# A change to a kernel

A Trainium2 kernel in Tile for eight cores. Each change is traced through the code before it is run; then its result is given, and at the end why.

## The inputs

From the reference program:

~~~python
kernel_name = 'mk_adj_ffn_d1_adj_r2_e0c368'
~~~

The reference program's inputs, by name, type and shape, before any split over the cores:

~~~text
x: bfloat16 [128, 64, 128]
adj: bfloat16 [64, 64]
L0_gnn_W1: bfloat16 [256, 128]
L0_gnn_b1: bfloat16 [256]
L0_gnn_g1: bfloat16 [256]
L0_gnn_be1: bfloat16 [256]
L0_gnn_W2: bfloat16 [128, 256]
L0_gnn_b2: bfloat16 [128]
L0_gnn_g2: bfloat16 [128]
L0_gnn_be2: bfloat16 [128]
L0_ffn_router_w: bfloat16 [8, 128]
L0_ffn_w1: bfloat16 [8, 341, 128]
L0_ffn_w2: bfloat16 [8, 128, 341]
L0_ffn_w3: bfloat16 [8, 341, 128]
~~~

## The kernel

This version passes the check below. Parts that the changes do not touch are left out, as marked.

~~~python
import concourse.bass as bass
import concourse.tile as tile
from concourse import mybir
from concourse.libnrt import PhysicalAddress, fabric_of
from concourse.replica_groups import get_dma_mask_from_physical, logical_to_physical_core_id
BF = mybir.dt.bfloat16
F32 = mybir.dt.float32
AF = mybir.ActivationFunctionType
ALU = mybir.AluOpType
AX = mybir.AxisListType
ET = mybir.EngineType
EPS = 1e-5
TOK = 1024
NT = 8
E, H, C = 8, 341, 128
T, Q = 11, 31
# ... lines 17 to 22 stand in the diff
    nc = tc.nc
    with (
        tc.sbuf_pool(name="const", bufs=1) as cp,
        tc.sbuf_pool(name="act", bufs=4) as wp,
        tc.psum_pool(name="ps", bufs=1) as pp,
        tc.manual_schedule(engines={ET.PE, ET.Activation, ET.DVE, ET.Pool, ET.SP}),
    ):
        body(tc, nc, ins, outs[0], cp, wp, pp)
def body(tc, nc, ins, out, cp, wp, pp):
    V, S, G, PE = nc.vector, nc.scalar, nc.gpsimd, nc.tensor
    group = [list(range(8))]
    def sb(shape, dt, name, pool=cp, **kw):
        return pool.tile(shape, dt, name=name, **kw)
    def psum(name, tag, dt):
        return pp.tile([128, 512 if dt is F32 else 1024], dt, name=name, tag=tag, bufs={"g": 6, "w": 1, "d": 1}[tag])
    def psg(name, dt=F32):
        return psum(name, "g", dt)
    def psw(name, dt=F32):
        return psum(name, "w", dt)
    def psd(name, dt=F32):
        return psum(name, "d", dt)
    x_tok = sb([128, NT, C], BF, "x_tok")
    adj = sb([128, 64], BF, "adj")
    xr = ins["x"].rearrange("b n c -> (b n) c").rearrange("(t p) c -> p t c", p=128)
    w1n = sb([128, 2, 128], BF, "w1n")
    w2n = sb([128, 256], BF, "w2n")
    rwn = sb([8, 128], BF, "rwn")
    bn = sb([128, 6], BF, "bn")
    nat = {nm: sb([KP, NG, T * C], BF, nm + "nat") for nm in ("w1", "w3")}
    nat["w2"] = sb([C, E, H], BF, "w2nat")
    for t in (0, 2):
        nc.sync.dma_start(out=x_tok[:, t:t + 2, :], in_=xr[:, t:t + 2, :])
    nc.sync.dma_start(out=w1n[:], in_=ins["L0_gnn_W1"].rearrange("(j p) c -> p j c", p=128))
    for t in (4, 6):
        nc.sync.dma_start(out=x_tok[:, t:t + 2, :], in_=xr[:, t:t + 2, :])
    nc.sync.dma_start(out=w2n[:], in_=ins["L0_gnn_W2"][:, :])
    nc.sync.dma_start(out=rwn[:], in_=ins["L0_ffn_router_w"][:, :])
    for nm in ("w1", "w3"):
        nc.sync.dma_start(
            out=nat[nm][:],
            in_=ins["L0_ffn_" + nm].rearrange("e h c -> (e h c)").rearrange("(g p f) -> p g f", g=NG, p=KP))
    rank = nc.sync.partition_id()
    epsc = sb([128, 1], F32, "epsc")
    V.memset(epsc[:], EPS)
    warm = sb([128, 1], F32, "warm")
    S.activation(warm[:], epsc[:], AF.Sqrt)
    ones_f = sb([128, 128], F32, "ones_f")
    id_f = sb([128, 128], F32, "id_f")
    id2 = sb([64, 2, 64], F32, "id2")
    a64 = sb([64, 2, 64], F32, "a64")
    mhalf = sb([128, 4], F32, "mhalf")
    V.memset(mhalf[:], -0.5)
    G.memset(ones_f[:], 1.0)
    G.affine_select(out=id_f[:], in_=ones_f[:], compare_op=ALU.is_equal, fill=0.0, base=0,
                    pattern=[[-1, 128]], channel_multiplier=1)
    G.dma_start(out=adj[:], in_=ins["adj"][:, :].unsqueeze(0).to_broadcast([2, 64, 64]))
    G.dma_start(out=bn[:, 0:2], in_=ins["L0_gnn_g1"].rearrange("(j p) -> p j", p=128))
    G.dma_start(out=bn[:, 2:4], in_=ins["L0_gnn_be1"].rearrange("(j p) -> p j", p=128))
    jmat = sb([128, 1], BF, "jmat")
    V.memset(jmat[:], 1.0 / C)
    ident = sb([128, 128], BF, "ident")
    V.tensor_copy(ident[:], id_f[:])
    offd = sb([128, 64], BF, "offd")
    for pb in (slice(0, 64), slice(64, 128)):
        V.tensor_scalar(offd[pb, :], id_f[pb, pb], -1.0, 1.0, ALU.mult, ALU.add)
    cmat = sb([128, 128], BF, "cmat")
    V.tensor_scalar(cmat[:], id_f[:], -1.0 / C, None, ALU.add)
    def keep_warm(ps, n):
        for _ in range(n):
            PE.matmul(ps[:, 0:128], lhsT=ident[:], rhs=ident[:], start=True, stop=True)
    idle0 = psw("idle0")
    keep_warm(idle0, 13)
    twice = lambda m: m.unsqueeze(1).to_broadcast([64, 2, 64])
    flat = lambda m: m.rearrange("p a b -> p (a b)")
    V.tensor_copy(id2[:], twice(id_f[0:64, 0:64]))
    dg = psg("dg")
    st = sb([128, NT, 6], F32, "st")
    mv = sb([128, NT, 2], F32, "mv")
    rstd = sb([128, NT], F32, "rstd")
    xTn = sb([128, 2, 512], BF, "xTn")
    w1T = sb([128, 256], BF, "w1T_gnn")
    w1c = sb([128, 256], BF, "w1c")
    w2T = sb([128, 264], BF, "w2T_gnn")
    gs = sb([128, NT, 256], BF, "gs")
# ... lines 107 to 116 left out
    def ln_sqrt(hf):
        sl = slice(4 * hf, 4 * hf + 4)
        S.activation(rstd[:, sl], mv[:, sl, 1], AF.Sqrt, bias=epsc[:, 0:1], scale=1.0)
    def ln_rec(hf):
        sl = slice(4 * hf, 4 * hf + 4)
        V.reciprocal(rstd[:, sl], rstd[:, sl])
    xT_ps = [psd("xT_ps0", BF), psg("xT_ps1", BF)]
    def x_trans(ts):
        for t in ts:
            PE.transpose(xT_ps[t // 4][:, t % 4 * 128:(t % 4 + 1) * 128], x_tok[:, t, :], ident[:])
    g_ps = {}
    def lin1(t):
        if t % 2 == 0:
            g_ps[t] = psg(f"g{t}")
        g = g_ps[t // 2 * 2][:, (t % 2) * 256:(t % 2) * 256 + 256]
        g_ps[t, 0] = g
        PE.matmul(g, lhsT=xTn[:, t // 4, (t % 4) * 128:(t % 4 + 1) * 128], rhs=w1c[:], start=True, stop=True)
    def lin1_out(t, eng):
        if eng is S:
            S.activation(gs[:, t, :], g_ps[t, 0], AF.Identity, scale=rstd[:, t:t + 1])
        else:
            eng.tensor_scalar(gs[:, t, :], g_ps[t, 0], rstd[:, t:t + 1], None, ALU.mult)
    x_trans(range(4))
    keep_warm(idle0, 1)
    wt_ps = psg("wt_ps", BF)
    for j in range(2):
        PE.transpose(wt_ps[:, j * 128:(j + 1) * 128], w1n[:, j, :], ident[:])
    keep_warm(idle0, 2)
    x_trans(range(4, 6))
    S.copy(xTn[:, 0, :], xT_ps[0][:, 0:512])
    for t in range(4):
        ln_stats(t)
    G.tensor_tensor(a64[:], twice(adj[0:64, :]), id2[:], ALU.add)
    for t in range(4):
        ln_aggr(t)
    ln_sqrt(0)
    V.scalar_tensor_tensor(junk[:], adj[:], 1.0, offd[:], ALU.mult, ALU.mult, accum_out=rsum[:])
    PE.matmul(dg[:, 0:1], lhsT=flat(a64[:]), rhs=ones_f[0:64, 0:1], start=True, stop=True)
    S.copy(w1T[:], wt_ps[:, 0:256])
    S.activation(dinv[:], dg[:, 0:1], AF.Sqrt, bias=rsum[:, 0:1], scale=1.0)
    ln_stats(4)
    ln_rec(0)
    for t in (5, 6):
        ln_stats(t)
    w1c_ps = psg("w1c_ps")
    PE.matmul(w1c_ps[:, 0:256], lhsT=cmat[:], rhs=w1T[:], start=True, stop=True)
    S.copy(w1c[:], w1c_ps[:, 0:256])
    x_trans(range(6, 8))
    keep_warm(psg("idle1"), 2)
    V.reciprocal(dinv[:], dinv[:])
    V.tensor_scalar(ahs[:, 1, :], a64[:, 0, :], dinv[0:64, 0:1], None, ALU.mult)
    ln_stats(7)
    for t in range(4, 8):
        ln_aggr(t)
    for t in range(4):
        lin1(t)
    ahT_ps = psw("ahT_ps")
    for b in range(2):
        PE.matmul(ahT_ps[:, 64 * b:64 * b + 64], lhsT=flat(ahs[:, 1 - b:3 - b, :]), rhs=id_f[0:64, 0:64],
                  start=True, stop=True)
    S.copy(xTn[:, 1, :], xT_ps[1][:, 0:512])
    lin1_out(0, S)
    lin1_out(1, S)
    lin1_out(2, V)
    lin1_out(3, V)
    ln_sqrt(1)
    S.activation(ahT[:], ahT_ps[:, 0:128], AF.Identity, scale=dinv[:, 0:1])
    S.dma_start(out=nat["w2"][:], in_=ins["L0_ffn_w2"].rearrange("e c h -> c e h"))
    ln_rec(1)
    for t in range(4, 8):
        lin1(t)
    for j in range(2):
        PE.transpose(wt_ps[:, 256 + j * 128:256 + (j + 1) * 128], w2n[:, j * 128:(j + 1) * 128], ident[:])
    PE.transpose(wt_ps[:, 512:520], rwn[:], ident[0:8, 0:8])
    for t in range(4, 8):
        lin1_out(t, S)
    S.copy(w2T[:], wt_ps[:, 256:520])
    h_ps = [[None, None], [None, None]]
    st1 = sb([128, 2, 2, 6], F32, "st1")
    for nh in range(2):
        for j in range(2):
            p = psg(f"h{j}{nh}")
            for t in range(4):
                PE.matmul(p[:, t * 128:(t + 1) * 128], lhsT=gs[:, 4 * nh + t, j * 128:(j + 1) * 128], rhs=ahT[:],
                          start=True, stop=True)
            V.bn_stats(st1[:, j, nh, :], p[:])
            h_ps[j][nh] = p
    G.dma_start(out=bn[:, 4:5], in_=ins["L0_gnn_g2"].rearrange("(j p) -> p j", p=128))
    G.dma_start(out=bn[:, 5:6], in_=ins["L0_gnn_be2"].rearrange("(j p) -> p j", p=128))
    xT = sb([128, 2, 512], BF, "xT")
    def reorder(eng, dst, src, **kw):
        d = dst.rearrange("c (a b p) -> c a p b", a=2, b=2)
        s = src.rearrange("c (a p b) -> c a p b", a=2, b=2)
        if kw:
# ... lines 211 to 229 stand in the diff
        with tc.collective(replica_groups=group, shared_outs=[rcv[:]], sems=1, stream=name) as cc:
            inc = cc.remote_dma_broadcast_einops(rcv[:], src, remote_sem=cc.sems[0], repeat="R p f -> S p R f")
            cc.wait_inc(cc.sems[0], inc, acquire=[rcv[:]])
        return rcv
    for hf in range(2):
        G.tensor_copy(xT[:, hf, :].rearrange("c (a b p) -> c a p b", a=2, b=2),
# ... lines 236 to 267 stand in the diff
    gm1 = sb([128, 2], F32, "gm1")
    bi1 = sb([128, 2], F32, "bi1")
    nbe1 = sb([128, 1], F32, "nbe1")
    V.tensor_scalar(nbe1[:], bnf[:, 3:4], -1.0, None, ALU.mult)
    for j in range(2):
        V.bn_aggr(mv1[:, j, :], r1[:, :, 12 * j:12 * j + 12])
    S.activation(sd1[:], mv1[:, :, 1], AF.Sqrt, bias=epsc[:, 0:1], scale=1.0)
    V.tensor_tensor(gm1[:], mv1[:, :, 0], bnf[:, 0:2], ALU.mult)
    V.scalar_tensor_tensor(bi1[:, 0:1], sd1[:, 0:1], bnf[:, 2:3], gm1[:, 0:1], ALU.mult, ALU.subtract)
    V.scalar_tensor_tensor(bi1[:, 1:2], sd1[:, 1:2], nbe1[:, 0:1], gm1[:, 1:2], ALU.mult, ALU.add)
    V.reciprocal(rs1[:], sd1[:])
# ... lines 279 to 285 stand in the diff
        S.activation(u[:, 0, sl], h_ps[0][nh][:], AF.Relu, bias=bi1[:, 0:1], scale=bnf[:, 0:1])
        V.tensor_scalar(u[:, 1, sl], h_ps[1][nh][:], bnf[:, 1:2], bi1[:, 1:2], ALU.mult, ALU.max)
    ob = sb([128, 2, 512], BF, "ob")
    st2 = sb([128, 2, 6], F32, "st2")
    mvl = sb([128, 2], F32, "mvl")
    nml = sb([128, 1], F32, "nml")
    o_ps = []
    for nh in range(2):
        p = psg(f"o{nh}")
        for j in range(2):
            PE.matmul(p[:], lhsT=w2s[:, j, :],
                      rhs=u[:, j, nh * 512:(nh + 1) * 512], start=(j == 0), stop=(j == 1))
        V.bn_stats(st2[:, nh, :], p[:])
# ... lines 299 to 323 stand in the diff
    s2 = sb([128, 1], F32, "s2")
    dmg = sb([128, 1], F32, "dmg")
# ... lines 326 to 334 stand in the diff
    V.scalar_tensor_tensor(dmg[:], mvl[:, 0:1], mv2[:, 0:1], bnf[:, 4:5], ALU.subtract, ALU.mult)
    V.reciprocal(rs2[:], sd2[:])
    V.scalar_tensor_tensor(t2b[:], dmg[:], rs2[:, 0:1], bnf[:, 5:6], ALU.mult, ALU.add)
    V.tensor_scalar(cms[:], cmg[:], rs2[:, 0:1], None, ALU.mult)
# ... lines 339 to 463 stand in the diff
    orow = out.rearrange("b n c -> (b n) c").rearrange("(r h a p b) c -> h a p r (b c)", r=8, h=2, a=2, b=2)
    def evac(hf, a0, a1):
        S.copy(yo[hf][:, a0 * 256:a1 * 256], y[hf][a0][:, 0:(a1 - a0) * 256])
    def send(cc, pieces):
        for arm in tc.SwitchCoreId([ET.Pool], n=128):
            r = arm.logical % 8
            dst = PhysicalAddress.from_phys(logical_to_physical_core_id(rank0(arm)))
            for k, hf, a0, a1 in pieces:
                cs = slice(a0 * 256, a1 * 256)
                g = gath[:, :, hf, cs]
                if r == 0:
                    if k == 0:
                        cc.wait_entry_barrier(synchronizes=[gath[:]])
                    cc.wait_inc(cc.sems[k], sum(
                        get_dma_mask_from_physical(logical_to_physical_core_id(arm.logical + q),
                                                   arm.pa.phys).bit_count() for q in range(1, 8)), acquire=[g])
                else:
                    cc.remote_dma(g[:, r, :], yo[hf][:, cs], remote_sem=cc.sems[k], pid=dst.pnc, routing_id=dst.rid,
                                  dma_engine_mask=get_dma_mask_from_physical(arm.pa.phys, dst.phys))
        pairs = [(hf, a, slice(a * 256, (a + 1) * 256)) for _, hf, a0, a1 in pieces for a in range(a0, a1)]
        with tc.If(rank == 0):
            for hf, a, ca in pairs:
# ... lines 486 to 593 stand in the diff
~~~

## The check

Each version is built for the chip and then run in the instruction-level simulator with its race detector on. The run must end, and the outputs must be finite and agree with the reference within bounds. A version can fail by a data race, a semaphore race, a deadlock, NaN or inf, wrong values, a read of memory that it has not written, or a refusal by the build. The simulator fills memory that was never written with NaN and refuses most reads of bytes that still belong to an earlier tile. Tile gives a tile its slot at its first write; tiles of one tag take their slots in the order in which the code first writes them, while other ready work may be reordered; a deadlock over slots is found when the kernel is built. The race detector takes semaphore waits and drains, with what follows from them, as order. Queue order serves between TensorE's matmuls and transposes, except in the row-tile case below; on another engine it does not order a compute instruction's write after an earlier compute instruction's read, whatever the distance. It also counts as data races, when nothing orders them, two engines on one PSUM bank and 32-partition quadrant, reads included; two matmuls from different row tiles of one tiling mode into one bank and quadrant; and two Pool instructions in which different Q7 cores both read or both write the same 16 partitions, the cores being counted from each operand's start partition. A wait on an engine's compute instruction covers its earlier compute instructions. Most reads of SBUF or PSUM bytes last written under another tensor's name are refused, padding included.

## Change 1, to the kernel above

~~~diff
--- before.py
+++ after.py
@@ -17,6 +17,8 @@
 NG = 2
 KP = 124
 NCH = NG * T
+HU = 114
+CAP = 64
 def input_shard_spec():
     return {"x": (("core_a", "core_b", "hbm"), None, None)}
 def kernel(tc, ins, outs):
@@ -211,19 +213,36 @@
             eng.activation(d, s, AF.Identity, **kw)
         else:
             eng.copy(d, s)
-    wT = {"w1": sb([128, NCH, KP], BF, "w1T"), "w3": sb([128, NCH, KP], BF, "w3T"), "w2": sb([KP, NCH, C], BF, "w2T")}
-    def wtrans(nm, j0, ps):
+    wT = {nm: sb([128, E, 3 * HU], BF, nm + "T") for nm in ("w1", "w3")}
+    w2p = sb([C, E, 3 * HU], BF, "w2p")
+    w2x = sb([HU, 3 * E, C], BF, "w2x")
+    for m in (wT["w1"], wT["w3"], w2p):
+        G.memset(m[:, :, H:], 0.0)
+    def wtrans(nm, j0):
+        ps = {0: psg, 16: psd, 8: psw}[j0](f"tp{nm}{j0}", BF)
         n = min(8, NCH - j0)
-        w, rows = (C, KP) if nm == "w2" else (KP, 128)
         for i in range(n):
             g, t = divmod(j0 + i, T)
-            if nm == "w2":
-                PE.transpose(ps[0:KP, i * w:(i + 1) * w], w2p[:, j0 + i, :, :].rearrange("c e q -> c (e q)"), ident[:])
-            else:
-                PE.transpose(ps[:, i * w:(i + 1) * w], nat[nm][:, g, t * C:(t + 1) * C], ident[0:KP, 0:KP])
-        def evac(eng, a=0, b=n):
-            d = wT[nm][:, j0 + a:j0 + b, :].rearrange("p a b -> p (a b)")
-            (S.copy if eng is S else V.tensor_copy)(d, ps[0:rows, a * w:b * w])
+            PE.transpose(ps[:, i * KP:(i + 1) * KP], nat[nm][:, g, t * C:(t + 1) * C], ident[0:KP, 0:KP])
+        def evac(eng):
+            for g in range(NG):
+                a, b = max(j0, g * T), min(j0 + n, g * T + T)
+                if a < b:
+                    d = wT[nm][:, 4 * g:4 * g + 4, (a - g * T) * Q:(b - g * T) * Q]
+                    (S.copy if eng is S else V.tensor_copy)(
+                        d.rearrange("c e (t q) -> c t e q", q=Q),
+                        ps[:, (a - j0) * KP:(b - j0) * KP].rearrange("c (t e q) -> c t e q", e=4, q=Q))
+        return evac
+    def w2_perm(e0, e1):
+        G.tensor_copy(w2p[:, e0:e1, 0:H].rearrange("c e (t q) -> c e t q", q=Q),
+                      nat["w2"][:, e0:e1, :].rearrange("c e (q t) -> c e t q", t=T))
+    def w2_trans(b, ps):
+        for i in range(8):
+            e, k = divmod(8 * b + i, 3)
+            PE.transpose(ps[0:HU, i * C:(i + 1) * C], w2p[:, e, k * HU:(k + 1) * HU], ident[:])
+        def evac(eng, a=0, z=8):
+            (S.copy if eng is S else V.tensor_copy)(
+                w2x[:, 8 * b + a:8 * b + z, :].rearrange("p a b -> p (a b)"), ps[0:HU, a * C:z * C])
         return evac
     def exchange(src, n, name):
         rcv = sb([128, 8, n], F32, name)
@@ -236,32 +255,33 @@
                       xTn[:, hf, :].rearrange("c (a p b) -> c a p b", a=2, b=2))
     rwc_ps = psw("rwc_ps")
     PE.matmul(rwc_ps[:, 0:8], lhsT=cmat[:], rhs=w2T[:, 256:264], start=True, stop=True)
-    rwf = sb([128, 8], F32, "rwf")
-    rwb = sb([128, 2, 8], BF, "rwb")
-    S.copy(rwf[:], rwc_ps[:, 0:8])
+    rwf = sb([128, 16], F32, "rwf")
+    rwb = sb([128, 2, 16], BF, "rwb")
+    S.copy(rwf[:, 0:8], rwc_ps[:, 0:8])
     r1 = exchange(st1[:].rearrange("p a b c -> p (a b c)"), 24, "bn1")
-    sel = sb([32, 32, Q], BF, "sel")
-    wtrans("w1", 0, psg("tp0", BF))(S)
-    ev = wtrans("w1", 16, psd("tp2", BF))
-    ev1 = wtrans("w1", 8, psw("tp1", BF))
+    G.tensor_copy(rwf[:, 8:16:2], rwf[:, 1:8:2])
+    G.tensor_copy(rwf[:, 9:16:2], rwf[:, 0:8:2])
+    wtrans("w1", 0)(S)
+    ev = wtrans("w1", 16)
+    ev1 = wtrans("w1", 8)
     ev1(S)
     ev(V)
-    ev3 = [wtrans("w3", 0, psd("tp3", BF)), wtrans("w3", 16, psg("tp5", BF)), wtrans("w3", 8, psw("tp4", BF))]
+    ev3 = [wtrans("w3", 0), wtrans("w3", 16), wtrans("w3", 8)]
     keep_warm(psg("idle3"), 8)
-    V.tensor_copy(rwb[:, 0, :], rwf[:])
     bnf = sb([128, 6], F32, "bnf")
     V.tensor_copy(bnf[:], bn[:])
+    V.tensor_copy(rwb[:, 0, :], rwf[:])
     V.tensor_tensor(rwb[:, 1, :], rwf[:], rwb[:, 0, :], ALU.subtract)
-    w2p = sb([C, NCH, 4, Q], BF, "w2p")
-    def w2_perm(j0, j1):
-        g, t0 = divmod(j0, T)
-        G.tensor_copy(w2p[:, j0:j1, :, :], nat["w2"][:, 4 * g:4 * g + 4, :]
-                      .rearrange("c e (q t) -> c t e q", t=T)[:, t0:t0 + j1 - j0, :, :])
     cmg = sb([128, 128], F32, "cmg")
-    rwg = sb([128, 8], F32, "rwg")
+    rwg = sb([128, 16], F32, "rwg")
     G.tensor_scalar(cmg[:], cmat[:], bnf[:, 4:5], 1.0, ALU.mult, ALU.mult)
     G.tensor_scalar(rwg[:], rwf[:], bnf[:, 4:5], 1.0, ALU.mult, ALU.mult)
-    w2_perm(0, 5)
+    upto = sb([128, 128], BF, "upto")
+    iot = sb([128, 2, CAP], BF, "iot")
+    G.affine_select(out=upto[:], in_=ones_f[:], compare_op=ALU.is_ge, fill=0.0, base=0,
+                    pattern=[[1, 128]], channel_multiplier=-1)
+    G.iota(iot[:], pattern=[[CAP, 2], [1, CAP]], base=1, channel_multiplier=0, allow_small_or_imprecise_dtypes=True)
+    w2_perm(0, 3)
     mv1 = sb([128, 2, 2], F32, "mv1")
     sd1 = sb([128, 2], F32, "sd1")
     rs1 = sb([128, 2], F32, "rs1")
@@ -279,7 +299,7 @@
     w2s = sb([128, 2, 128], BF, "w2s")
     for j in range(2):
         G.tensor_scalar(w2s[:, j, :], w2T[:, j * 128:(j + 1) * 128], rs1[:, j:j + 1], 1.0, ALU.mult, ALU.mult)
-    w2_perm(5, 11)
+    w2_perm(3, 5)
     u = sb([128, 2, TOK], BF, "u")
     for nh in range(2):
         sl = slice(nh * 512, (nh + 1) * 512)
@@ -299,25 +319,27 @@
         o_ps.append(p)
     r2 = exchange(st2[:].rearrange("p a b -> p (a b)"), 12, "bn2")
     ev3[2](S)
-    ev3[0](S)
-    xc = []
-    for hf in range(2):
-        p = psg(f"xc{hf}")
-        PE.matmul(p[:], lhsT=cmat[:], rhs=xT[:, hf, :], start=True, stop=False)
-        xc.append(p)
-    lg = psd("lg")
+    ev3[1](S)
+    xm = [psg("xm0"), psw("xm1")]
+    tile_of = lambda m, t: m[:, t // 4, (t % 4) * 128:(t % 4 + 1) * 128]
+    def centred(hf, src, w, start):
+        for i in range(4):
+            PE.matmul(xm[hf][:, i * 128:(i + 1) * 128], lhsT=tile_of(src, 4 * hf + i), rhs=w,
+                      start=start and i == 0, stop=False, skip_group_check=True)
     def logits(src, w, start):
         for i in range(8):
             for k in range(2):
-                PE.matmul(lg[:, i * 8:(i + 1) * 8], lhsT=src[:, i // 4, (i % 4) * 128:(i % 4 + 1) * 128],
-                          rhs=w[:, k, :], start=start and i == 0 and k == 0, stop=False, skip_group_check=True)
+                PE.matmul(lg[:, i * 8:(i + 1) * 8], lhsT=tile_of(src, i), rhs=w[:, k, i % 2 * 8:i % 2 * 8 + 8],
+                          start=start and i == 0 and k == 0, stop=False, skip_group_check=True)
+    for hf in range(2):
+        centred(hf, xT, cmat[:], True)
+    lg = psd("lg")
     logits(xT, rwb, True)
     V.bn_aggr(mvl[:], st2[:].rearrange("p a b -> p (a b)"))
     V.tensor_scalar(nml[:], mvl[:, 0:1], -1.0, None, ALU.mult)
     reorder(S, ob[:, 0, :], o_ps[0][:], bias=nml[:, 0:1], scale=1.0)
-    ev3[1](V)
-    w2_perm(11, 16)
-    w2_perm(16, 22)
+    ev3[0](V)
+    w2_perm(5, 6)
     mv2 = sb([128, 2], F32, "mv2")
     sd2 = sb([128, 1], F32, "sd2")
     rs2 = sb([128, 1], F32, "rs2")
@@ -326,9 +348,8 @@
     t2 = sb([128, 1], F32, "t2")
     t2b = sb([128, 1], BF, "t2b")
     cms = sb([128, 128], BF, "cms")
-    ct2 = sb([128, 1], F32, "ct2")
-    rsf = sb([128, 8], F32, "rsf")
-    rsb = sb([128, 2, 8], BF, "rsb")
+    rsf = sb([128, 16], F32, "rsf")
+    rsb = sb([128, 2, 16], BF, "rsb")
     V.bn_aggr(mv2[:], r2[:].rearrange("p a b -> p (a b)"))
     S.activation(sd2[:], mv2[:, 1:2], AF.Sqrt, bias=epsc[:, 0:1], scale=1.0)
     reorder(S, ob[:, 1, :], o_ps[1][:], bias=nml[:, 0:1], scale=1.0)
@@ -339,125 +360,166 @@
     G.tensor_scalar(rsf[:], rwg[:], rs2[:, 0:1], 1.0, ALU.mult, ALU.mult)
     G.tensor_copy(rsb[:, 0, :], rsf[:])
     G.tensor_tensor(rsb[:, 1, :], rsf[:], rsb[:, 0, :], ALU.subtract)
+    w2_perm(6, 8)
     V.scalar_tensor_tensor(t2[:], dmg[:], rs2[:, 0:1], bnf[:, 5:6], ALU.mult, ALU.add)
-    ct_ps = psg("ct_ps")
-    ev2 = wtrans("w2", 0, psg("tpw20", BF))
-    ev2b = wtrans("w2", 8, psw("tpw21", BF))
-    ev2(S, 4, 8)
+    V.tensor_tensor(s2[:], rs2[:], bnf[:, 4:5], ALU.mult)
     idle2 = psg("idle2")
-    PE.matmul(ct_ps[:, 0:1], lhsT=cmat[:], rhs=t2b[:], start=True, stop=True)
-    PE.matmul(xc[0][:], lhsT=cms[:], rhs=ob[:, 0, :], start=False, stop=True)
-    PE.matmul(xc[1][:], lhsT=cms[:], rhs=ob[:, 1, :], start=False, stop=True)
-    V.tensor_copy(ct2[:], ct_ps[:, 0:1])
-    V.tensor_tensor(s2[:], rs2[:], bnf[:, 4:5], ALU.mult)
-    ev2(V, 0, 4)
-    ev2b(V, 0, 4)
-    ev2b(V, 4, 8)
+    ev2 = [w2_trans(0, psg("tpw20", BF))]
+    t2row = t2b[:, 0:1].to_broadcast([128, 128])
+    def centred_t2(hf):
+        PE.matmul(xm[hf][:].rearrange("p (t c) -> p t c", t=4), lhsT=t2row,
+                  rhs=cmat[:].unsqueeze(1).to_broadcast([128, 4, 128]), start=False, stop=False, skip_group_check=True)
+    centred_t2(0)
+    centred(0, ob, cms[:], False)
     logits(ob, rsb, False)
-    PE.matmul(lg[:, 0:64].rearrange("p (t e) -> p t e", e=8), lhsT=t2b[:, 0:1].to_broadcast([128, 128]),
-              rhs=rwb[:, 0:1, :].to_broadcast([128, 8, 8]), start=False, stop=True, skip_group_check=True)
-    ev2c = wtrans("w2", 16, psw("tpw22", BF))
-    sq = [sb([128, 512], BF, f"sq{hf}") for hf in range(2)]
-    xcs = [sb([128, 512], F32, f"xcs{hf}") for hf in range(2)]
-    rs = sb([128, 4], F32, "rs")
+    PE.matmul(lg[:, 0:64].rearrange("p (t e) -> p t e", e=16), lhsT=t2row,
+              rhs=rwb[:, 0:1, :].to_broadcast([128, 4, 16]), start=False, stop=True, skip_group_check=True)
+    centred_t2(1)
+    centred(1, ob, cms[:], False)
+    ones_b = sb([128, 1], BF, "ones_b")
+    V.memset(ones_b[:], 1.0)
+    m8 = sb([128, 8, 8], F32, "m8")
+    mk = sb([128, 8, 8], BF, "mk")
+    posm = sb([128, 8, 8], BF, "posm")
+    flag = sb([1, 1], mybir.dt.int32, "flag")
+    lgv = lg[:, 0:64].rearrange("p (t e) -> p t e", e=8)
+    bc = lambda a: a.to_broadcast([128, 8, 8])
+    sqj = sb([128, 128], BF, "sqj")
+    ss = sb([128, 8], F32, "ss")
+    rs = sb([128, 8], F32, "rs")
     rr = sb([128, 8], F32, "rr")
-    rb = sb([128, 8], BF, "rb")
-    xhT = sb([128, 2, 512], BF, "xhT")
-    vr = [None, None]
-    rB = [None, None]
-    def ln2_var(hf):
-        vr[hf] = psg("vr0") if hf == 0 else psw("vr1")
+    xh = sb([128, NT, 128], BF, "xh")
+    zb = sb([128, 1], F32, "zb")
+    for hf in range(2):
         for t in range(4):
-            PE.matmul(vr[hf][:, t:t + 1], lhsT=sq[hf][:, t * 128:(t + 1) * 128], rhs=jmat[:], start=True, stop=True)
-    def ln2_bcast(hf):
-        rB[hf] = psg("rB0") if hf == 0 else psw("rB1")
-        for t in range(4):
-            PE.matmul(rB[hf][:, t * 128:(t + 1) * 128], lhsT=rb[:, 4 * hf + t:4 * hf + t + 1].to_broadcast([128, 128]),
-                      rhs=ident[:], start=True, stop=True)
-    def ln2_out(hf, c=slice(0, 512)):
-        V.tensor_tensor(xhT[:, hf, c], rB[hf][:, c], xcs[hf][:, c], ALU.mult)
-    dd, m8, d, th, den, ex, mk, em, em2 = ([sb([128, 4, 8], F32, f"{n}{h}") for h in range(2)]
-                                       for n in ("dd", "m8", "d", "th", "den", "ex", "mk", "em", "em2"))
-    gt = [sb([128, 4, 8], BF, f"gt{h}") for h in range(2)]
-    s12 = [sb([128, 4, 1], F32, f"s12{h}") for h in range(2)]
-    gtT = [sb([32, 128], BF, f"gtT{h}") for h in range(2)]
-    gB = sb([KP, 2, NG, 512], BF, "gB")
-    bc = lambda a: a.to_broadcast([128, 4, 8])
-    def gates_top(h):
-        for t in range(4):
-            V.max(m8[h][:, t, :], lg[:, 32 * h + 8 * t:32 * h + 8 * t + 8])
-    def gates_max(h):
-        l = lg[:, 32 * h:32 * h + 32].rearrange("p (t e) -> p t e", e=8)
-        V.tensor_tensor(dd[h][:], l, bc(m8[h][:, :, 0:1]), ALU.subtract)
-    def gates_mask(h):
-        l = lg[:, 32 * h:32 * h + 32].rearrange("p (t e) -> p t e", e=8)
-        V.tensor_tensor(mk[h][:], l, bc(m8[h][:, :, 1:2]), ALU.is_ge)
-    def gates_a(h):
-        V.tensor_tensor(d[h][:], dd[h][:], bc(rr[:, 4 * h:4 * h + 4].unsqueeze(2)), ALU.mult)
-        S.activation(th[h][:], d[h][:], AF.Tanh, bias=zb[:, 0:1], scale=0.5)
-    def gates_b(h):
-        V.tensor_scalar(den[h][:], th[h][:], -1.0, 1.0, ALU.mult, ALU.add)
-        V.reciprocal(den[h][:], den[h][:])
-        V.scalar_tensor_tensor(ex[h][:], th[h][:], 1.0, den[h][:], ALU.add, ALU.mult)
-        V.scalar_tensor_tensor(em2[h][:], mk[h][:], 1e-9, ex[h][:], ALU.add, ALU.mult)
-        V.tensor_tensor(em[h][:], ex[h][:], mk[h][:], ALU.mult)
-        V.tensor_reduce(s12[h][:, :, 0], em2[h][:], AX.X, ALU.add)
-        V.reciprocal(s12[h][:], s12[h][:])
-        V.tensor_tensor(gt[h][:], em[h][:], bc(s12[h][:]), ALU.mult)
-    def gates_t(h):
-        tp = psw(f"gtT_ps{h}", BF)
-        PE.transpose(tp[0:32, 0:128], gt[h][:].rearrange("p t e -> p (t e)"), ident[:])
-        V.tensor_copy(gtT[h][:], tp[0:32, 0:128])
-    def gates_c(h, g, eng):
-        gp = psg(f"gp{h}{g}")
-        for t in range(4):
-            k = t * 8 + 4 * g
-            PE.matmul(gp[0:KP, t * 128:(t + 1) * 128], lhsT=sel[:, k:k + 4, :].rearrange("p a b -> p (a b)"),
-                      rhs=gtT[h][:], start=True, stop=True)
-        (S.copy if eng is S else V.tensor_copy)(gB[:, h, g, :], gp[0:KP, :])
-        return gp
-    zb = sb([128, 1], F32, "zb")
-    vs = sb([128, 4], F32, "vs")
+            S.activation(sqj[:], xm[hf][:, t * 128:(t + 1) * 128], AF.Square, accum_out=ss[:, 4 * hf + t:4 * hf + t + 1])
+        S.activation(rs[:, 4 * hf:4 * hf + 4], ss[:, 4 * hf:4 * hf + 4], AF.Sqrt, bias=epsc[:, 0:1], scale=1.0 / C)
+    for t in range(8):
+        V.max(m8[:, t, :], lgv[:, t, :])
+    V.tensor_tensor(mk[:], lgv, bc(m8[:, :, 1:2]), ALU.is_ge)
+    V.reciprocal(rr[:, 0:4], rs[:, 0:4])
+    S.activation(zb[:], rs[:, 7:8], AF.Silu, scale=0.0)
+    keep_warm(idle2, 8)
+    pos = psg("pos")
+    PE.matmul(pos[:, 0:64], lhsT=upto[:], rhs=mk[:].rearrange("p t e -> p (t e)"), start=True, stop=True)
+    PE.matmul(pos[0:1, 64:128], lhsT=ones_b[:], rhs=mk[:].rearrange("p t e -> p (t e)"), start=True, stop=True)
+    V.tensor_tensor(posm[:], pos[:, 0:64].rearrange("p (t e) -> p t e", e=8), mk[:], ALU.mult)
+    def xhat(t, eng):
+        src = xm[t // 4][:, (t % 4) * 128:(t % 4 + 1) * 128]
+        if eng is S:
+            S.activation(xh[:, t, :], src, AF.Identity, scale=rr[:, t:t + 1])
+        else:
+            V.tensor_scalar(xh[:, t, :], src, rr[:, t:t + 1], None, ALU.mult)
+    oh = sb([128, NT, 8, CAP], BF, "oh")
+    xs = [sb([128, 4, 2, 4, CAP], BF, f"xs{h}") for h in range(2)]
+    def onehot(eng, t, rnd, dst):
+        eng.tensor_tensor(dst, iot[:, rnd:rnd + 1, :].to_broadcast([128, 8, CAP]),
+                          posm[:, t, :].unsqueeze(2).to_broadcast([128, 8, CAP]), ALU.is_equal)
+    def to_slots(t, m, dst, eng, nm, bank=psg):
+        p = bank(f"{nm}{t}")
+        PE.matmul(p[:], lhsT=xh[:, t, :], rhs=m.rearrange("p i k -> p (i k)"), start=True, stop=True)
+        for_s = dst[:, :, (t % 4) // 2, t % 2::2, :]
+        return lambda e=eng: (S.copy if e is S else V.tensor_copy)(
+            for_s, p[:].rearrange("c (a i k) -> c a i k", a=4, i=2))
+    dd, th, den, ex, em, em2 = (sb([128, 8, 8], F32, n) for n in ("dd", "th", "den", "ex", "em", "em2"))
+    gt = sb([128, 8, 8], BF, "gt")
+    s12 = sb([128, 8, 1], F32, "s12")
+    def gates_a():
+        V.tensor_tensor(dd[:], lgv, bc(m8[:, :, 0:1]), ALU.subtract)
+    def gates_b():
+        V.tensor_tensor(dd[:], dd[:], bc(rr[:].unsqueeze(2)), ALU.mult)
+        S.activation(th[:], dd[:], AF.Tanh, bias=zb[:, 0:1], scale=0.5)
+    def gates_c():
+        V.tensor_scalar(den[:], th[:], -1.0, 1.0, ALU.mult, ALU.add)
+        V.reciprocal(den[:], den[:])
+        V.scalar_tensor_tensor(ex[:], th[:], 1.0, den[:], ALU.add, ALU.mult)
+        V.scalar_tensor_tensor(em2[:], mk[:], 1e-9, ex[:], ALU.add, ALU.mult)
+        V.tensor_tensor(em[:], ex[:], mk[:], ALU.mult)
+        V.tensor_reduce(s12[:, :, 0], em2[:], AX.X, ALU.add)
+        V.reciprocal(s12[:], s12[:])
+        V.tensor_tensor(gt[:], em[:], bc(s12[:]), ALU.mult)
+    def gated(eng, t, dst, m):
+        eng.tensor_tensor(dst, m, gt[:, t, :].unsqueeze(2).to_broadcast([128, 8, CAP]), ALU.mult)
+    ohT = sb([128, NT, 4, 128], BF, "ohT")
+    def from_slots(t0, ms, dst, eng, nm, bank=psg):
+        p = bank(f"{nm}{t0}", BF)
+        for i, m in enumerate(ms):
+            for a in range(4):
+                PE.transpose(p[:, (4 * i + a) * 128:(4 * i + a + 1) * 128],
+                             m[:, 2 * a:2 * a + 2, :].rearrange("p i k -> p (i k)"), ident[:])
+        (S.copy if eng is S else V.tensor_copy)(dst.rearrange("p t a k -> p (t a k)"), p[:])
     x1T = sb([128, 2, 512], BF, "x1T")
     def resid(hf):
         G.tensor_scalar(x1T[:, hf, :], ob[:, hf, :], s2[:, 0:1], t2[:, 0:1], ALU.mult, ALU.add)
         G.tensor_tensor(x1T[:, hf, :], x1T[:, hf, :], xT[:, hf, :], ALU.add)
+    def up(src, n, nm, bank1=psg, bank3=psg, sfx=""):
+        p1 = bank1(f"p1_{nm}_{n}")
+        p3 = bank3(f"p3_{nm}_{n}")
+        for p, w in ((p1, "w1"), (p3, "w3")):
+            for i in range(2):
+                e, k = divmod(2 * n + i, 3)
+                x = src[:, e // 2, :, 1:3, :] if e % 2 else src[:, e // 2, :, 0:4:3, :]
+                PE.matmul(p[0:HU, i * 256:(i + 1) * 256].rearrange("p (s x k) -> p s x k", s=2, x=2),
+                          lhsT=wT[w][:, e, k * HU:(k + 1) * HU], rhs=x, start=True, stop=True)
+        s = sb([HU, 512], BF, "s" + sfx, wp, bufs=6)
+        h = sb([HU, 512], BF, "h" + sfx, wp, bufs=8)
+        def act():
+            S.activation(s[:], p1[0:HU, :], AF.Silu)
+        def fin():
+            V.tensor_tensor(h[:], p3[0:HU, :], s[:], ALU.mult)
+        return h, act, fin
+    def down(yb, h, n):
+        for i in range(2):
+            e, k = divmod(2 * n + i, 3)
+            for s in range(2):
+                o = (e % 2 * 2 + s) * 128
+                PE.matmul(yb[:, o:o + 128], lhsT=h[:, i * 256 + s * 128:i * 256 + (s + 1) * 128],
+                          rhs=w2x[:, 2 * n + i, :], start=(e % 2 == 0 and k == 0 and s == 0),
+                          stop=(k == 2), skip_group_check=True)
+    Y = [sb([128, 4, 2, 2, 128], BF, f"Y{h}") for h in range(2)]
+    def y_out(dst, a, yb):
+        S.copy(dst[0:64, a].rearrange("p x s c -> p (x s c)"), yb[0:64, :])
+        for x in range(2):
+            V.tensor_copy(dst[64:128, a, x].rearrange("p s c -> p (s c)"), yb[64:128, (1 - x) * 256:(2 - x) * 256])
+    def combine(bank, o, t, src, eps_, first, last):
+        for a in eps_:
+            PE.matmul(bank[:, o:o + 128], lhsT=ohT[:, t, a, :], rhs=src[:, a, t % 2, (t % 4) // 2, :],
+                      start=first and a == eps_[0], stop=False, skip_group_check=True)
+        if last:
+            PE.matmul(bank[:, o:o + 128], lhsT=tile_of(x1T, t), rhs=ident[:], start=False, stop=True,
+                      skip_group_check=True)
+    def overflow():
+        ohT2 = sb([128, 4, 4, 128], BF, "ohT2")
+        xs2 = sb([128, 4, 2, 4, CAP], BF, "xs2")
+        Y2 = sb([128, 4, 2, 2, 128], BF, "Y2")
+        for hf in range(2):
+            for t0 in (0, 2):
+                ms = []
+                for t in (4 * hf + t0, 4 * hf + t0 + 1):
+                    m = sb([128, 8, CAP], BF, "oh2", wp, bufs=2)
+                    onehot(V, t, RND2, m[:])
+                    to_slots(t, m[:], xs2, S, "e", psd)()
+                    gated(V, t, m[:], m[:])
+                    ms.append(m)
+                from_slots(4 * hf + t0, ms, ohT2[:, t0:t0 + 2], S, "f", psw)
+            for a in range(4):
+                hs = []
+                for n in range(3 * a, 3 * a + 3):
+                    h, act, fin = up(xs2, n, f"x{hf}", psd, psw, "2")
+                    act()
+                    fin()
+                    hs.append((h, n))
+                yb = psd(f"z{hf}{a}")
+                for h, n in hs:
+                    down(yb, h, n)
+                y_out(Y2, a, yb)
+            cp_ = psw(f"cor{hf}")
+            for t in range(4):
+                for a in range(4):
+                    PE.matmul(cp_[:, t * 128:(t + 1) * 128], lhsT=Y2[:, a, t % 2, t // 2, :], rhs=ohT2[:, t, a, :],
+                              start=(t == 0 and a == 0), stop=(a == 3), skip_group_check=True)
+            V.tensor_tensor(x1T[:, hf, :], x1T[:, hf, :], cp_[:], ALU.add)
     y = {}
-    vv, hg = {}, {}
-    seq = [(hf, j) for hf in range(2) for j in range(NCH)]
-    NB = 14
-    def up(hf, j, copy):
-        p1 = psg(f"p1_{hf}_{j}")
-        p3 = psg(f"p3_{hf}_{j}")
-        for c in (slice(0, 256), slice(256, 512)) if (hf, j) == (0, 0) else (slice(0, 512),):
-            PE.matmul(p1[0:KP, c], lhsT=wT["w1"][:, j, :], rhs=xhT[:, hf, c], start=True, stop=True)
-            PE.matmul(p3[0:KP, c], lhsT=wT["w3"][:, j, :], rhs=xhT[:, hf, c], start=True, stop=True)
-        s = sb([KP, 512], BF, "s", wp, bufs=6)
-        h3 = sb([KP, 512], BF, "h3", wp, bufs=6) if copy else p3
-        v = sb([KP, 512], BF, "v", wp, bufs=NB)
-        def act():
-            S.activation(s[:], p1[0:KP, :], AF.Silu)
-            if copy:
-                S.copy(h3[:], p3[0:KP, :])
-        def fin(c=slice(0, 512)):
-            V.tensor_tensor(v[:, c], h3[0:KP, c], s[:, c], ALU.mult)
-            vv[hf, j] = v
-        return act, fin
-    def gate(i, c=slice(0, 512)):
-        hf, j = seq[i]
-        if c.start == 0:
-            hg[hf, j] = sb([KP, 512], BF, "hgt", wp, bufs=NCH + 4)
-        eng = V if i % 5 in (1, 3) or i == 0 or i >= 2 * NCH - 3 else G
-        eng.tensor_tensor(hg[hf, j][:, c], gB[:, hf, j // T, c], vv[hf, j][:, c], ALU.mult)
-    ybank = lambda hf, t: (y[hf][t // 2 if hf else 0], (t % 2 if hf else t) * 128)
-    def down(hf, j, t):
-        b, o = ybank(hf, t)
-        PE.matmul(b[:, o:o + 128], lhsT=hg[hf, j][:, t * 128:(t + 1) * 128], rhs=wT["w2"][:, j, :],
-                  start=(j == 0 and o == 0), stop=False, skip_group_check=True)
-    def down_x(hf, t):
-        b, o = ybank(hf, t)
-        PE.matmul(b[:, o:o + 128], lhsT=x1T[:, hf, t * 128:(t + 1) * 128], rhs=ident[:],
-                  start=False, stop=True, skip_group_check=True)
     yo = [sb([128, 512], BF, f"yo{hf}") for hf in range(2)]
     gath = sb([128, 8, 2, 512], BF, "gath")
     rank0 = lambda arm: arm.logical - arm.logical % 8
@@ -486,108 +548,91 @@
                 nc.sync.dma_start(out=orow[hf, a][:, 0:1, :], in_=yo[hf][:, ca].unsqueeze(1))
             for hf, a, ca in pairs:
                 nc.sync.dma_start(out=orow[hf, a][:, 1:8, :], in_=gath[:, 1:8, hf, ca])
+    ND = 12
+    RND1, RND2 = 0, 1
     def moe(cc):
-        done, fin_prev = 0, None
-        down_n = [0, 0]
-        def downs(i, lag, a):
-            if i - lag < down_n[a]:
-                return
-            h, k = seq[down_n[a]]
-            down_n[a] += 1
-            if k == 0 and h == 0 and a == 0:
-                y[0] = [psd("y0")]
-            if k == 0 and h == 1 and a == 0:
-                y[1] = [psw("y1a"), psd("y1b")]
-            for t in (2 * a, 2 * a + 1):
-                down(h, k, t)
-        for i, (hf, j) in enumerate(seq):
-            copy = i in (0, 2, 4) or (5 < i < 18 and i % 2 == 0) or (i >= 18 and i % 3 == 0)
-            act, fin = up(hf, j, copy)
-            if i == 3:
-                gates_t(0)
+        hs, fin_prev = {}, None
+        yb = {}
+        def downs(n):
+            hf, k = divmod(n, ND)
+            a = k // 3
+            if k % 3 == 0:
+                yb[hf, a] = (psd, psw)[a % 2](f"y{hf}{a}")
+            down(yb[hf, a], hs.pop(n), k)
+            if k % 3 == 2:
+                y_out(Y[hf], a, yb[hf, a])
+        def spread(n):
+            if n == 0:
+                ev2[0](V, 0, 4)
+                ev2[0](S, 4, 8)
+                gates_a()
+                V.reciprocal(rr[:, 4:8], rs[:, 4:8])
+                V.tensor_reduce(flag[:], pos[0:1, 64:128], AX.X, ALU.max)
+            if n == 1:
+                ev2.append(w2_trans(1, psg("tpw21", BF)))
+                ev2[1](S, 0, 4)
+                ev2[1](V, 4, 8)
+                gates_b()
+            if n == 2:
+                gates_c()
+                for t in range(4, 8):
+                    xhat(t, S if t % 2 else V)
+            if n in (3, 4, 5, 6):
+                onehot(V, n + 1, RND1, oh[:, n + 1])
+            if n == 3:
+                for t in range(4):
+                    gated(V if t in (1, 3) else G, t, oh_g[:, t], oh[:, t])
+                resid(0)
+                resid(1)
+            if n == 8:
+                for t in range(4, 8):
+                    gated(G, t, oh_g[:, t], oh[:, t])
+            if n == 4:
+                ev2.append(w2_trans(2, psg("tpw22", BF)))
+                ev2[2](S, 0, 4)
+                ev2[2](V, 4, 8)
+            if n in (5, 6, 7, 8):
+                to_slots(n - 1, oh[:, n - 1], xs[1], S if n % 2 else V, "d")()
+            if n in (9, 10, 16, 17):
+                t0 = {9: 0, 10: 2, 16: 4, 17: 6}[n]
+                from_slots(t0, [oh_g[:, t0], oh_g[:, t0 + 1]], ohT[:, t0:t0 + 2], S if n % 2 else V, "t")
+            if n == 14:
+                fv = nc.values_load(flag[0:1, 0:1], engines=[ET.PE, ET.Activation, ET.DVE, ET.Pool, ET.SP],
+                                    min_val=0, max_val=128,
+                                    skip_runtime_bounds_check_because="the number of a 128-token tile's tokens")
+                with tc.If(fv > OVER):
+                    overflow()
+            if n == 15:
+                y[0] = [psg("yt0")]
+                for t in range(4):
+                    combine(y[0][0], t * 128, t, Y[0], range(4), t == 0, True)
+                evac(0, 0, 2)
+                send(cc, [(0, 0, 0, 2)])
+        for n in range(2 * ND):
+            hf, k = divmod(n, ND)
+            h, act, fin = up(xs[hf], k, str(hf))
+            hs[n] = h
+            spread(n)
             act()
-            if i == 4:
-                gates_c(0, 0, S)
-            if i == 0:
-                ln2_var(1)
-                gates_b(0)
-                V.tensor_scalar(vs[:], vr[1][:, 0:4], EPS, None, ALU.add)
-                G.tensor_tensor(rr[:, 4:8], vs[:], mhalf[:], ALU.pow)
-                G.tensor_copy(rb[:, 4:8], rr[:, 4:8])
-                resid(1)
-            if i == 2 * NCH - 1:
-                gate(done)
-                done += 1
-            if fin_prev:
-                fin_prev()
-            fin_prev = fin
-            if i == 4:
-                gates_top(1)
-                gates_max(1)
-                gates_mask(1)
-                gate(0)
-                done = 1
-            if i == 5:
-                gates_a(1)
-            if i == 7:
-                gates_c(0, 1, S)
-                ln2_bcast(1)
-            if i == 8:
-                ln2_out(1)
-            if i == 10:
-                gates_b(1)
-            if i == 16:
-                gates_t(1)
-            if i in (18, 19):
-                gates_c(1, i - 18, S)
-            while i >= 4 and done < min(i - 1, 2 * i - 5):
-                gate(done)
-                done += 1
-            if i >= 5:
-                lag = min(8, 5 + (i - 5) // 3)
-                downs(i, lag, 0)
-                downs(i, lag if i < NCH + 8 else NCH, 1)
-                if i == NCH + 7:
-                    for t in range(4):
-                        down_x(0, t)
-                    evac(0, 0, 2)
-                    send(cc, [(0, 0, 0, 2)])
-        for c in (slice(0, 256), slice(256, 512)):
-            fin_prev(c)
-            for i in range(done, 2 * NCH):
-                gate(i, c)
-        while down_n[0] < 2 * NCH:
-            downs(99, 0, 0)
-            if down_n[0] < 2 * NCH:
-                downs(99, 0, 1)
+            fin()
+            if n >= 2:
+                downs(n - 2)
+        downs(2 * ND - 2)
+        downs(2 * ND - 1)
+        y[1] = [psg("yt1a"), psg("yt1b")]
         for a in range(2):
-            while down_n[a] < 2 * NCH:
-                downs(99, 0, a)
-            down_x(1, 2 * a)
-            down_x(1, 2 * a + 1)
+            for t in (4 + 2 * a, 5 + 2 * a):
+                combine(y[1][a], t % 2 * 128, t, Y[1], range(4), t % 2 == 0, True)
             evac(1, a, a + 1)
         send(cc, [(1, 1, 0, 1), (2, 1, 1, 2)])
-    S.activation(sq[0][:], xc[0][:], AF.Square, bias=ct2[:, 0:1], scale=1.0)
-    S.activation(xcs[1][:], xc[1][:], AF.Identity, bias=ct2[:, 0:1], scale=1.0)
-    V.tensor_scalar(xcs[0][:], xc[0][:], ct2[:, 0:1], None, ALU.add)
-    gates_top(0)
-    ln2_var(0)
-    S.activation(rs[:], vr[0][:, 0:4], AF.Sqrt, bias=epsc[:, 0:1], scale=1.0)
-    S.activation(zb[:], rs[:, 3:4], AF.Silu, scale=0.0)
-    with nc.allow_low_precision("scale of a bf16 activation"):
-        V.reciprocal(rb[:, 0:4], rs[:])
-    keep_warm(idle2, 8)
-    ln2_bcast(0)
-    keep_warm(idle2, 8)
-    V.reciprocal(rr[:, 0:4], rs[:])
-    gates_max(0)
-    gates_a(0)
-    for c in (slice(0, 256), slice(256, 512)):
-        ln2_out(0, c)
-    ev2c(V)
-    gates_mask(0)
-    G.tensor_tensor(sq[1][:], xcs[1][:], xcs[1][:], ALU.mult)
-    G.tensor_copy(sel[:], id_f[0:32, 0:32].unsqueeze(2).to_broadcast([32, 32, Q]))
-    resid(0)
+    OVER = CAP
+    oh_g = sb([128, NT, 8, CAP], BF, "oh_g")
+    for t in range(4):
+        xhat(t, S)
+    for t in range(4):
+        onehot(V, t, RND1, oh[:, t])
+    evs = [to_slots(t, oh[:, t], xs[0], S if t < 2 else V, "d") for t in range(4)]
+    for ev in evs:
+        ev()
     with tc.collective(replica_groups=group, shared_outs=[gath[:]], sems=3, stream="out") as cc:
         moe(cc)
~~~

### Trace

1. Hunks in order.
   - HU=114 and CAP=64 are added.
   - wT["w1"/"w3"] become [128,8,342], w2p [128,8,342], w2x [114,24,128]. Pad column 341 is zeroed on Pool. wtrans picks its own bank.
   - rwf/rwb/rwg/rsf/rsb widen to 16 columns. upto and iot are new.
   - w2_perm is split by experts.
   - xm0 (tag g) and xm1 (tag w) replace xc, token-major. lg stays on tag d.
   - Layer norm, masks, slot positions, one-hot dispatch, up/down, combine and a runtime overflow branch are new.
   - moe now runs 24 steps; evac and send stay.

2. Weight layout. nat row p of group g is (e,q) with 11 rows, so h = 11q+t. wtrans writes `wT[nm][:, 4 * g:4 * g + 4, (a - g * T) * Q:...]`, so h' = 31t+q. For j0=0, j=0..7 give g=0, t=0..7. For j0=8, t=8..10 of g=0 and t=0..4 of g=1. For j0=16, six blocks cover t=5..10. Eight blocks take 992 of 1024 bf16 columns. w2_perm maps "(q t)" to "t q", the same order. Column 341 is zeroed by `G.memset(m[:, :, H:], 0.0)`, so all 342 columns have a writer.

3. w2x. w2_trans(0) takes chunks 0..7, experts 0..2, given by w2_perm(0,3). w2_trans(1) takes 8..15, experts 2..5, given by (3,5) and (5,6). w2_trans(2) takes 16..23, experts 5..7, given by (6,8). Evacuations come at n=0, 1, 4. downs(n) reads chunks 2n, 2n+1 in loop n+2: chunk 8 is first read in loop 6, chunk 16 in loop 10. Each has its writer earlier.

4. Does the pair swap agree everywhere? rwf columns 8,10,12,14 take 1,3,5,7 and 9,11,13,15 take 0,2,4,6. Odd tiles use columns 8..15 in logits, and the t2 matmul over [128,4,16] pairs even and odd tiles the same way. to_slots writes x positions t%2 and t%2+2: expert 2a at x=0 (even tile) and 3 (odd); expert 2a+1 at 2 (even) and 1 (odd). up reads `0:4:3` and `1:3` accordingly. down puts the odd expert's odd tile on partitions 0..63; y_out copies 0..63 straight and 64..127 with `(1 - x) * 256`. So even tiles hold experts 2a, 2a+1 and odd tiles 2a+1, 2a, the order that from_slots transposes. It agrees.

5. Slot positions. upto[p,j]=1 where j>=p, so pos is an inclusive count, 1..128, exact in bf16. iot row 0 is 1..64, row 1 is 65..128. Unchosen entries are 0 and match nothing. The second matmul into pos has start=True and clears bits, not data, as the Trainium skill's PSUM page states; neither accumulates later.

6. Accumulation groups. In xm only i=0 has start; the other columns find clear bits and overwrite, then centred_t2 and ob add. No matmul into xm has stop=True. The PSUM page says last_mm has no observable effect on hardware, and `skip_group_check=True` is set on all of them. down starts once per bank, at e even, k=0, s=0, with 128 output partitions and six chunks. combine starts only at t=0 (hf 0) or at each bank's first tile (hf 1). These hold.

7. Tag d: w1 j0=16, w3 j0=16, lg, y00. lg waits for ev3[1], which the diff runs before it. y00 is first written in loop 2; lg's last reader is gates_a at n=0. Tag w: w3 j0=8 goes by ev3[2], then xm1, last read by xhat at n=2; y01 is first written in loop 5. Neither tag forms a cycle.

8. Tag g, six slots. Early: four h banks, w3 j0=0 and idle3 make six, with w1 j0=0 already evacuated. Later: xm0, tpw20, idle2, pos, then d0..d3. At d3 the tiles that must stay are tpw20, pos, d0..d3, exactly six. Does xm0 go in time? Its readers are the Squares and xhat(0..3) on ScalarE, all written before the evacuations of d. idle2 has no reader. So d3 gets a slot. up(0) takes the slots of d0 and d1 after evs; spread(0) frees tpw20 and pos. In a middle trip, n=9: p1, p3 and t0 are live beside at most two earlier banks.

9. Overflow, before the hf 0 combine at n=14. downs(11) ran in loop 13, so y03's w bank is done; y10 is written only after spread(14). Tags d and w are therefore both free. Inside, "e", "f", p1, p3, z and cor each end before the next of their tag is written. Its three h tiles fit eight buffers. xs2 is fully written: four tiles cover s=0,1 and x=0..3. The correction goes to x1T, written by resid at n=3 and read by combine from n=15.

10. First reads in the loop. xs[0] is filled by evs before moe. oh[:,4..7] are written at n=3..6 and dispatched at n=5..8; xs[1] is first read at n=12. gt exists at n=2; oh_g[0..3] at n=3, transposed at n=9, 10; oh_g[4..7] at n=8, transposed at 16, 17. rr[:,4:8] comes at n=0, before gates_b at n=1 and xhat(4..7) at n=2. All precede.

11. Operand legality. Pool reads and writes only SBUF in gated, resid and w2_perm, all from partition 0, so the core split matches. VectorE has at most one PSUM input in `p3 * s`, `pos * mk` and `lgv - m8`. PSUM outputs of transposes are bf16 at unit step. flag is int32 from an fp32 max, a max rather than an accumulation. The Trainium skill does not say how a builder treats that reduction.

12. Races. ScalarE and VectorE share xm1, tpw2x and yb banks. Accesses to one tile's bank are serialised by the framework's bank tracking; y_out moreover splits at partition 64. sqj is rewritten on ScalarE eight times as a tracked tile. The If on flag is a framework block, so its contents are scheduled as a unit.

13. Space: oh, oh_g, ohT are 8 KiB each, xs and Y 8 KiB each per pair, overflow about 28 KiB, while several [124,22,...] and gB tiles go. No total can be formed exactly with lines left out, and the listed sizes stay far under 208 KiB.

14. No fault was met. The riskiest new access is d3's slot in tag g; it closes through the ScalarE xhat(0..3) reads of xm0, written before any evacuation. Remaining doubt lies in the int32 max, the runtime branch and the unstopped xm group. The forecast is a pass.

Verdict before the run: it passes the check (chance of passing: 73 in 100).

### Result

The version passed the check.

## Why change 1 passed

A near version deadlocked:

~~~text
concourse.bass_interp.DeadlockException: Deadlock detected!
Tile h_971 (needed by I-916, BassTileConditionalBlock from kernel.py::603) is waiting for a slot of tag 'h' (without tag= or offset=, a tile's tag is its name) of pool 'act' (bufs=8); only 2 of that tag's slots are held (by h_877, h_891), but this control-flow block can't start until as many are free as its body uses.
If the tiles on a line above must be live at the same time, raise bufs= for their tag or give some of them another tag.
Core 0, ins I-1412, InstActivation from kernel.py::467 deadlocked waiting for instruction I-1376, InstActivation from kernel.py::467 to start in instruction I-1412
[cut]
~~~

From that version to this one:

~~~diff
--- before.py
+++ after.py
@@ -453,5 +453,5 @@
         G.tensor_scalar(x1T[:, hf, :], ob[:, hf, :], s2[:, 0:1], t2[:, 0:1], ALU.mult, ALU.add)
         G.tensor_tensor(x1T[:, hf, :], x1T[:, hf, :], xT[:, hf, :], ALU.add)
-    def up(src, n, nm, bank1=psg, bank3=psg):
+    def up(src, n, nm, bank1=psg, bank3=psg, sfx=""):
         p1 = bank1(f"p1_{nm}_{n}")
         p3 = bank3(f"p3_{nm}_{n}")
@@ -462,6 +462,6 @@
                 PE.matmul(p[0:HU, i * 256:(i + 1) * 256].rearrange("p (s x k) -> p s x k", s=2, x=2),
                           lhsT=wT[w][:, e, k * HU:(k + 1) * HU], rhs=x, start=True, stop=True)
-        s = sb([HU, 512], BF, "s", wp, bufs=6)
-        h = sb([HU, 512], BF, "h", wp, bufs=8)
+        s = sb([HU, 512], BF, "s" + sfx, wp, bufs=6)
+        h = sb([HU, 512], BF, "h" + sfx, wp, bufs=8)
         def act():
             S.activation(s[:], p1[0:HU, :], AF.Silu)
@@ -506,5 +506,5 @@
                 hs = []
                 for n in range(3 * a, 3 * a + 3):
-                    h, act, fin = up(xs2, n, f"x{hf}", psd, psw)
+                    h, act, fin = up(xs2, n, f"x{hf}", psd, psw, "2")
                     act()
                     fin()
~~~

The easiest place to break is the runtime block `with tc.If(fv > OVER): overflow()` at `n == 14`. By the near version's message (the rule comes from there), such a block cannot start until as many slots of a tag are free as its body uses. `overflow()` calls `up` 2 × 4 × 3 = 24 times, on a tag of 8 buffers.

The block stands in the middle of the pipeline. When `spread(14)` runs, `downs(11)` was the last call, so the `h` tiles of steps 12 and 13 are filled and waiting for `downs(12)` and `downs(13)`. These come after the block: `downs(12)` ends loop 14 and `downs(13)` ends loop 15. They are likely the two named, `h_877` and `h_891`. With one shared tag the block waits for slots that only later work releases.

Here `"h" + sfx` and `"s" + sfx`, with `"2"` passed in `overflow`, give the block its own tags, of which no tile outside holds a slot. The two PSUM tags it shares, d and w, have one buffer each. Both are free, since `y_out` ran for step 8 (bank d) in loop 10 and for step 11 (bank w) in loop 13, and the next d bank is first written after `spread(14)`.

On a chip. No chip run of this version is shown, and a pass in the simulator leaves that open.

The trace in hindsight. Step 9 decided it, only in part. It rightly found tags d and w free before the block, but "Its three h tiles fit eight buffers" is false as the block's demand: three are live in each round, while the body makes 24 tiles on the tag, and in the near version six free slots of the eight did not let the block start. It also never says that steps 12 and 13 still hold `h` tiles outside, nor that the suffix `"2"` keeps the tags apart, which is the real protection. Step 13's 28 KiB recounts to 28,672 bytes with both suffixed tags included. The pass settles step 14's doubts, that the check accepts the int32 max, the runtime branch and the unstopped `xm` group. Whether the overflow arm was taken is not shown. Step 13 rests partly on left-out lines, and its "several [124,22,...]" is wrong: of the printed tiles that go, only the old `wT["w2"]` has that shape, while those of w1 and w3 were [128,22,124] and `w2p` was [128,22,4,31]. Step 3's list of writers is incomplete: expert 2 in `w2_trans(1)` comes from `w2_perm(0, 3)` and expert 5 in `w2_trans(2)` from `w2_perm(5, 6)`, both written earlier, so its conclusion stands.

To carry over. When a runtime `If` is placed inside a software pipeline, list for each pool tag its body uses which tiles from outside still hold slots at that point and whether their last readers come after the block; counting the body's own live tiles is not enough.
